# A change to a kernel

A Trainium2 kernel in raw Bass for eight cores. Each change is traced through the code before it is run; then its result is given, and at the end why.

## The inputs

From the reference program:

~~~python
kernel_name = 'mk_adaln_d1_jaxref_1024_43c8be'
def setup_inputs(seed: int = 0):
    np.random.seed(seed)
    _w = jnp.asarray
    def _L0_attn_setup():
        import jax, jax.numpy as jnp
        import numpy as np
        D_MODEL, N_HEADS, N_KV, HEAD_DIM, D_LAT = (1024, 8, 2, 128, 32)
        N_REP = N_HEADS // N_KV
        B, T = (2, 2048)
        key = jax.random.key(seed)
        ks = jax.random.split(key, 8)
        s = lambda fan_in: 1.0 / np.sqrt(fan_in)
        return {'x': jax.random.normal(ks[0], (B, T, D_MODEL), jnp.float32), 'wq': jax.random.normal(ks[1], (D_MODEL, N_HEADS * HEAD_DIM), jnp.float32) * s(D_MODEL), 'wk_down': jax.random.normal(ks[2], (D_MODEL, N_KV * D_LAT), jnp.float32) * s(D_MODEL), 'wv_down': jax.random.normal(ks[3], (D_MODEL, N_KV * D_LAT), jnp.float32) * s(D_MODEL), 'wk_up': jax.random.normal(ks[4], (D_LAT, HEAD_DIM), jnp.float32) * s(D_LAT), 'wv_up': jax.random.normal(ks[5], (D_LAT, HEAD_DIM), jnp.float32) * s(D_LAT), 'wo': jax.random.normal(ks[6], (N_HEADS * HEAD_DIM, D_MODEL), jnp.float32) * s(N_HEADS * HEAD_DIM)}
    _L0_attn_in = _L0_attn_setup()
    def _L0_ffn_setup():
        import jax, jax.numpy as jnp
        import numpy as np
        TOP_K = 2
        key = jax.random.key(seed)
        ks = jax.random.split(key, 8)
        B, T, D, H, E = (2, 2048, 1024, 512, 8)
        s = 1.0 / np.sqrt(D)
        return {'x': jax.random.normal(ks[0], (B, T, D), dtype=jnp.float32), 'W_g': jax.random.normal(ks[1], (D, E), dtype=jnp.float32) * s, 'W_gate': jax.random.normal(ks[2], (E, D, H), dtype=jnp.float32) * s, 'W_up': jax.random.normal(ks[3], (E, D, H), dtype=jnp.float32) * s, 'W_down': jax.random.normal(ks[4], (E, H, D), dtype=jnp.float32) * (1.0 / np.sqrt(H)), 'W_shared_gate': jax.random.normal(ks[5], (D, H), dtype=jnp.float32) * s, 'W_shared_up': jax.random.normal(ks[6], (D, H), dtype=jnp.float32) * s, 'W_shared_down': jax.random.normal(ks[7], (H, D), dtype=jnp.float32) * (1.0 / np.sqrt(H))}
    _L0_ffn_in = _L0_ffn_setup()
    _L0_c = _w((lambda *s: np.random.randn(*s).astype(np.float32) * 0.05)(8, 1024))
    _L0_wmod = _w((lambda *s: np.random.randn(*s).astype(np.float32) * 0.05)(1024, 6 * 1024) * (1024 ** -0.5))
    _d = {
        "L0_attn_x": _L0_attn_in["x"],
        "L0_attn_wq": _L0_attn_in["wq"],
        "L0_attn_wk_down": _L0_attn_in["wk_down"],
        "L0_attn_wv_down": _L0_attn_in["wv_down"],
        "L0_attn_wk_up": _L0_attn_in["wk_up"],
        "L0_attn_wv_up": _L0_attn_in["wv_up"],
        "L0_attn_wo": _L0_attn_in["wo"],
        "L0_ffn_W_g": _L0_ffn_in["W_g"],
        "L0_ffn_W_gate": _L0_ffn_in["W_gate"],
        "L0_ffn_W_up": _L0_ffn_in["W_up"],
        "L0_ffn_W_down": _L0_ffn_in["W_down"],
        "L0_ffn_W_shared_gate": _L0_ffn_in["W_shared_gate"],
        "L0_ffn_W_shared_up": _L0_ffn_in["W_shared_up"],
        "L0_ffn_W_shared_down": _L0_ffn_in["W_shared_down"],
        "L0_c": _L0_c,
        "L0_wmod": _L0_wmod,
    }
    _x0 = _d["L0_attn_x"]
    _d["L0_attn_x"] = jax.random.normal(jax.random.fold_in(jax.random.key(seed), 1), (8, 2048, 1024), dtype=_x0.dtype)
    del _x0
    return _d
~~~

## The kernel

This version passes the check below. Parts that the changes do not touch are left out, as marked.

~~~python
import numpy as np
import ml_dtypes
from contextlib import ExitStack
import concourse.bass as bass
import concourse.mybir as mybir
from concourse.bass_utils import run_bass_kernel_spmd
F32 = mybir.dt.float32
BF16 = mybir.dt.bfloat16
AX = mybir.AxisListType.X
ALU = mybir.AluOpType
ACT = mybir.ActivationFunctionType
T = 2048
# ... lines 13 to 28 left out
UNITS = [(c, p, j) for c in range(4) for p in range(4) for j in range(4 * c + 4)]
UNO = {u: n for n, u in enumerate(UNITS)}
NU = len(UNITS)
def units_to(c):
    return sum(4 * (4 * b + 4) for b in range(c))
def unit_span(u):
    c, p, j = UNITS[u]
# ... lines 36 to 87 left out
def attention(c):
    s = []
    for u in range(units_to(c), units_to(c + 1)):
        s.append(("u", u))
        for back in (3,):
            v = u - back
            if v >= 0 and UNITS[v][2] == 4 * UNITS[v][0] + 3:
                s.append(("nz", UNITS[v][0], UNITS[v][1]))
# ... lines 96 to 162 left out
def schedule():
# ... lines 164 to 194 left out
    s += [("pv", NU - 2), ("pv", NU - 1), ("nz", 3, 3), ("tail", 0), ("xt", 0)]
# ... lines 196 to 217 left out
        if x[0] in ("u", "tail"):
            new = 1 if x[0] == "u" else 2
            if new != phase:
                phase, n = new, 0
        if x[0] in ("wup", "wqt", "wqf", "mc", "mr", "wo", "tr", "kn", "qn", "out", "xr", "rt") or (x[0] == "pj" and x[3] == 0):
            at[x] = rings[phase][n % len(rings[phase])]
            n += 1
            if x[0] == "pj":
                for k in range(1, 4):
                    at[x[:3] + (k,)] = at[x]
    return at
def build_program():
    nc = bass.Bass("TRN2", target_bir_lowering=False, dynamic_dma_scratch_size=8192)
    dx = nc.dram_tensor("x", [T, D], F32, kind="ExternalInput")
    dwq = nc.dram_tensor("wq", [D, D], F32, kind="ExternalInput")
    dwkd = nc.dram_tensor("wk_down", [D, 64], F32, kind="ExternalInput")
    dwvd = nc.dram_tensor("wv_down", [D, 64], F32, kind="ExternalInput")
    dwku = nc.dram_tensor("wk_up", [LAT, 128], F32, kind="ExternalInput")
    dwvu = nc.dram_tensor("wv_up", [LAT, 128], F32, kind="ExternalInput")
    dwo = nc.dram_tensor("wo", [D, D], F32, kind="ExternalInput")
    dwg = nc.dram_tensor("w_g", [D, E], F32, kind="ExternalInput")
    dwgate = nc.dram_tensor("w_gate", [E, D, HE], F32, kind="ExternalInput")
    dwup = nc.dram_tensor("w_up", [E, D, HE], F32, kind="ExternalInput")
    dwdown = nc.dram_tensor("w_down", [E, HE, D], F32, kind="ExternalInput")
    dwsg = nc.dram_tensor("w_sg", [D, HE], F32, kind="ExternalInput")
    dwsu = nc.dram_tensor("w_su", [D, HE], F32, kind="ExternalInput")
    dwsd = nc.dram_tensor("w_sd", [HE, D], F32, kind="ExternalInput")
    dc_in = nc.dram_tensor("c_row", [D], F32, kind="ExternalInput")
    dwmod = nc.dram_tensor("wmod", [D, 6 * D], F32, kind="ExternalInput")
    d_h2 = nc.dram_tensor("h2_rows", [T, D], BF16, kind="Internal")
    dy = nc.dram_tensor("y", [T + 128, D], F32, kind="ExternalOutput")
    bf = ml_dtypes.bfloat16
    ii, jj = np.indices((128, 128))
    ob_np = np.zeros((128, 5, 8), np.float32)
    for p in range(4):
        ob_np[0:32, p, p] = 1.0
        ob_np[64:96, p, 4 + p] = 1.0
    ob_np[0:32, 4, 0:4] = 1.0
# ... lines 256 to 262 stand in the diff
    d_tri = nc.inline_tensor((ii < jj).astype(np.float32).astype(bf), name="c_tri")
    lane = np.arange(128, dtype=np.float32)
    minus = np.where((lane == 32) | (lane == 96), -1.0, 0.0)
    d_lane = nc.inline_tensor(np.stack([lane, T + lane, -(T + lane), -0.5 + 0 * lane, minus, 1e-30 + 0 * lane], 1)
                              .astype(np.float32), name="c_lane")
    ctx = ExitStack()
    with ctx:
        def sb(name, shape, dt):
            return nc.alloc_sbuf_tensor(name, shape, dt)
        def sem(name):
            return ctx.enter_context(nc.semaphore(name))
        base, _top = nc.bump_sbuf(220800)
        def at(name, shape, dt, off):
            return nc.alloc_sbuf_tensor_at(name, shape, dt, offset=base + off)
        w_q = [at("w_q%d" % q, [128, 7 * SLOT_ELEMS + 4 * HE], BF16, 4096 * q) for q in range(6)]
        def w_of(k, e):
            o = SLOT_ELEMS * phys(e) + HE * (k % 4)
            return w_q[k // 4][:, o:o + HE]
        def w_region(r):
            o = SLOT_ELEMS * (r // 6)
            return w_q[r % 6][:, o:o + 4 * HE]
        def every_fourth(rows, dc):
            o = 512 * (dc // 4)
            return rows[:, o:o + 512].rearrange("p (a u) -> p u a", u=4)[:, dc % 4, :]
        def low(name, shape, dt, page, off=0):
            return at(name, shape, dt, 4096 * (LOW + page) + off)
        def high(name, shape, dt, page, off=0):
            return at(name, shape, dt, 4096 * (UPP + PLACE.get(page, page)) + off)
        wm = low("wm", [128, 8, D], F32, 0)
        xr = low("xr", [128, NXR, D], F32, 8)
        hT = low("hT", [128, 8, 2 * D], BF16, 16)
        q_aug = high("q_aug", [128, 2, 2 * D], BF16, 0)
        k_aug = high("k_aug", [128, T], BF16, 2)
        va = high("va", [128, 16, 64], BF16, 3)
        ones32 = high("ones32", [128, 128], F32, 3, 2048)
        wupT = high("wupT", [128, 2, 32], BF16, 3, 2560)
        k2 = high("k2", [128, 512], BF16, 3, 2688)
        wq_aug = [high("wq_aug%d" % h, [128, 4, 4, 128], BF16, 4 + h) for h in range(2)]
        xTr = [high("xTr%d" % k, [128, NDC, 128], BF16, 4, 2048 * k) for k in range(2)]
# ... lines 302 to 307 left out
        masked = high("masked", [128, 128], BF16, 9, 3584)
# ... lines 309 to 343 left out
        identb = at("identb", [128, 128], BF16, 198656)
# ... lines 345 to 375 left out
        nb = at("nb", [128, 4, D], BF16, 212736)
        pT = at("pT", [128, 4, 2, 512], BF16, 200448)
        h_rows = [xg[:, 0, :], xg[:, 1, :]] + [high("h_rows%d" % k, [128, D], BF16, 0, 2048 * (k - 2))[:, :] for k in (2, 3)]
        y_rows = [yb[:, 0, :], yb[:, 1, :], high("y_rows2", [128, D], F32, 2)[:, :]]
        nln = at("nln", [8, 512], F32, 208640)
        bbf = at("bbf", [8, 512], BF16, 210688)
        rl = at("rl", [128, 512], F32, 208640)
        rr = at("rr", [128, 512], F32, 210688)
        sp = [ctx.enter_context(nc.psum_tensor("sp%d" % i, [128, 2, 512], F32)) for i in range(2)]
        ps = [sp[i // 2][:, i % 2, :] for i in range(4)]
        ps += [ctx.enter_context(nc.psum_tensor("ps%d" % i, [128, 512], F32))[:, :] for i in range(4, 8)]
        psb = [p.bitcast(BF16) for p in ps]
        d_const, d_id, d_c = sem("d_const"), sem("d_id"), sem("d_c")
        d_x = [sem("d_x%d" % k) for k in range(NXR)]
        d_mod = [sem("d_mod%d" % k) for k in range(8)]
        d_wup, d_kd, d_kv = sem("d_wup"), sem("d_kd"), sem("d_kv")
        d_wq = [sem("d_wq%d" % k) for k in range(8)]
        d_wo = [sem("d_wo%d" % k) for k in range(2)]
        d_bound = [sem("d_bound%d" % k) for k in range(2)]
        d_xw = [sem("d_xw%d" % k) for k in range(NX)]
        d_x1 = [sem("d_x1%d" % k) for k in range(NX)]
        d_h2w = [sem("d_h2w%d" % k) for k in range(2)]
        d_hg = [sem("d_hg%d" % k) for k in range(4)]
        d_yl = [sem("d_yl%d" % k) for k in range(4)]
        d_y = [sem("d_y%d" % k) for k in range(4)]
        d_xg = [sem("d_xg%d" % k) for k in range(2)]
        d_wsd = [sem("d_wsd%d" % k) for k in range(2)]
        d_ws, d_w7 = sem("d_ws"), sem("d_w7")
        d_wm = [sem("d_w_" + m) for m in ("gate", "up", "down")]
        d_sc = [sem("d_sc%d" % k) for k in range(2)]
        p_mod, p_wup = sem("p_mod"), sem("p_wup")
        p_wqt, p_wqm, p_wo, p_tr = sem("p_wqt"), sem("p_wqm"), sem("p_wo"), sem("p_tr")
        p_proj, p_nrm = sem("p_proj"), sem("p_nrm")
        p_s, p_pv, p_out = sem("p_s"), sem("p_pv"), sem("p_out")
        p_xr, p_rt, p_rank, p_map = sem("p_xr"), sem("p_rt"), sem("p_rank"), sem("p_map")
        p_xt, p_g, p_u, p_at, p_dn = sem("p_xt"), sem("p_g"), sem("p_u"), sem("p_at"), sem("p_dn")
        v_self, v_init = sem("v_self"), sem("v_init")
        p_row, v_row = sem("p_row"), sem("v_row")
        v_macc, v_mod, v_wup, v_wo = sem("v_macc"), sem("v_mod"), sem("v_wup"), sem("v_wo")
# ... lines 415 to 420 stand in the diff
        v_act, v_y = sem("v_act"), sem("v_y")
        a_c, a_n1, a_hT = sem("a_c"), sem("a_n1"), sem("a_hT")
        a_wqT, a_wq, a_proj, a_bd = sem("a_wqT"), sem("a_wq"), sem("a_proj"), sem("a_bd")
        a_exp, a_ln, a_rd, a_rexp, a_silu = sem("a_exp"), sem("a_ln"), sem("a_rd"), sem("a_rexp"), sem("a_silu")
        a_xt, a_aT, a_hot, a_xr = sem("a_xt"), sem("a_aT"), sem("a_hot"), sem("a_xr")
        g_rs1, g_rstd, g_n1 = sem("g_rs1"), sem("g_rstd"), sem("g_n1")
        g_wsd, g_part = sem("g_wsd"), sem("g_part")
        SCHED = schedule()
        XB = banks(SCHED)
        def y_place(t):
            return xw[ORDER[t] % NX][:, :] if ORDER[t] >= KEPT else y_rows[Y_AT[t]]
        def xr_done(i):
            return (v_xr, i + 1) if i < KEPT else (a_xr, i - KEPT + 1)
        def n1_done(i):
            return (a_n1, i + 1) if i < 4 else (g_n1, i - 3)
        def hT_at(dc, lo, w):
            c, o = lo // 512, 512 * (dc % 4) + lo % 512
            return hT[:, 2 * c + dc // 4, o:o + w]
        PROJ_DONE = {}
        for c in range(4):
            for n_, r in enumerate((4, 0, 2)):
                PROJ_DONE[(c, r)] = (a_proj, 3 * c + n_ + 1)
            for n_, r in enumerate((1, 3, 5)):
                PROJ_DONE[(c, r)] = (v_proj, 3 * c + n_ + 1)
        PRO = {4: 1, 0: 2, 1: 3, 2: 4, 3: 5, 5: 6}
        with nc.Block() as block:
            @block.sync
            def _(sync):
                wmod_k = dwmod.ap().rearrange("(p k) n -> k p n", k=8)
                def load_mod(m):
                    for k in range(8):
                        if m:
                            sync.wait_ge(v_macc, 8 * (m - 1) + k + 1)
                        sync.dma_start(out=wm[:, k, 0:D], in_=wmod_k[k, :, D * MCOL[m]:D * (MCOL[m] + 1)]
                                       ).then_inc(d_mod[k], 16)
                def load_x1(i):
                    if i >= NXR:
                        sync.wait_ge(*n1_done(i - NXR))
                    sync.dma_start(out=xr[:, i % NXR, 0:D], in_=dx[128 * i:128 * (i + 1), :]).then_inc(d_x[i % NXR], 16)
# ... lines 460 to 483 left out
                def load_h2(t):
# ... lines 485 to 487 left out
                    elif k < 2:
                        sync.wait_ge(p_pv, NU)
# ... lines 490 to 493 left out
                def load_y(t):
# ... lines 495 to 499 left out
                    else:
                        sync.wait_ge(p_pv, NU)
# ... lines 502 to 530 left out
            @block.gpsimd
            def _(gpsimd):
# ... lines 533 to 541 left out
                def factors(c):
                    gs = slice(4 * c, 4 * c + 4)
                    gpsimd.wait_ge(v_st, c + 1)
                    if c == 0:
                        gpsimd.wait_ge(d_const, 80)
                    gpsimd.tensor_tensor(st_l[:, gs, 2:3].rearrange("p a b -> p (a b)"),
                                         st_l[:, gs, 1:2].rearrange("p a b -> p (a b)"),
                                         lane_c[:, 3:4].to_broadcast([128, 4]), ALU.pow).then_inc(g_rs1, 1)
                    gpsimd.wait_ge(g_rs1, 2 * c + 1)
                    gpsimd.tensor_tensor(st_l[:, gs, 3:4], st_l[:, gs, 0:1], st_l[:, gs, 2:3],
                                         ALU.mult).then_inc(g_rs1, 1)
                def rstd(i):
                    gpsimd.wait_ge(v_mv, i + 1)
                    gpsimd.tensor_tensor(st_mv[:, i, 1:2], st_mv[:, i, 1:2], lane_c[:, 3:4], ALU.pow).then_inc(g_rstd, 1)
                def normalise1(i):
                    if i < 4:
                        return
                    gpsimd.wait_ge(g_rs1, 2 * (i // 4) + 2)
                    gpsimd.wait_ge(p_tr, 4 * (i // 4))
                    gpsimd.tensor_scalar(nb[:, i % 4, :], xr[:, i % NXR, 0:D], st_l[:, i, 2:3], st_l[:, i, 3:4],
                                         ALU.mult, ALU.add).then_inc(g_n1, 1)
                def fetch(region, e, q):
                    if q < 4:
                        side, src = q // 2, (dwsg, dwsu)[q // 2] if e == E else (dwgate, dwup)[q // 2][e]
                        rows = src.rearrange("(h p k) n -> h p k n", h=2, k=4)[q % 2]
                        dst = w_region(region).rearrange("p (k n) -> p k n", k=4)
                    else:
                        side = 2
                        rows = dwdown[e].rearrange("(c p) n -> p c n", p=128)[:, 2 * (q % 2):2 * (q % 2) + 2, :]
                        dst = w_region(region).rearrange("p (c n) -> p c n", c=2)
                    done = d_ws if e == E else d_w7 if e == 7 else d_wm[side]
                    gpsimd.dma_start(out=dst, in_=rows).then_inc(done, 16)
                def weights_last(q):
                    gpsimd.wait_ge(p_dn, 2 * NT)
                    fetch(q, 7, q)
                def weights(half, k):
                    region = UPP + PLACE.get(k, k) if half else k
                    if half == LOW:
                        if k < 8:
                            gpsimd.wait_ge(v_macc, 48)
                        elif k < 16:
                            gpsimd.wait_ge(*n1_done(k))
                        else:
                            gpsimd.wait_ge(p_proj, 6 * ((k - 16) // 2 + 1))
                    elif k == 0:
                        gpsimd.wait_ge(p_xt, 6)
                    elif k in (1, 9):
                        gpsimd.wait_ge(p_s, NU)
                    elif k == 2:
                        gpsimd.wait_ge(d_y[k], 16 * Y_USES[k])
                    elif k == 3:
                        gpsimd.wait_ge(p_pv, NU)
                    elif k in (4, 5, 22):
                        gpsimd.wait_ge(p_map, 4)
                    elif k in (7, 10):
                        gpsimd.wait_ge(p_out, 2 * NT)
                    elif k == 11:
                        gpsimd.wait_ge(v_h2, NT)
                    elif k in (6, 14):
                        gpsimd.wait_ge(p_row, 8)
                    elif k in (8, 23):
                        gpsimd.wait_ge(v_tab, 1)
                    elif k in (12, 13):
                        gpsimd.wait_ge(g_wsd, 8)
                        gpsimd.wait_ge(v_row, 8)
                    elif k == 15:
                        gpsimd.wait_ge(p_wup, 1)
                    elif k == 16:
                        gpsimd.wait_ge(v_kvb, 1)
                    elif k == 17:
                        gpsimd.wait_ge(p_mod, 2)
                    elif k in (18, 19, 20, 21):
                        gpsimd.wait_ge(d_x1[k - 18], 16 * (NT // NX))
                    fetch(region, *held(region))
                def scale_wsd(n):
                    if n == 0:
                        gpsimd.wait_ge(v_macc, 48)
                        gpsimd.wait_ge(v_row, 8)
                    gpsimd.wait_ge(d_wsd[n % 2], 16 * (n // 2 + 1))
                    cols = slice(512 * (n % 2), 512 * (n % 2 + 1))
                    gpsimd.tensor_tensor(w_of(16 + n, E), wsd_in[n % 2][:], gbv[:, cols],
                                         ALU.mult).then_inc(g_wsd, 1)
                def weight_parts(q):
                    gpsimd.wait_ge(v_hot, q + 1)
                    hot = r_map[q % 2][:, :, 2, :]
                    for k in range(3):
                        part = r_hi[:, k, 8 * q:8 * q + 8, None].to_broadcast([128, 8, NR])
                        gpsimd.tensor_tensor(r_map[q % 2][:, :, 3 + k, :], hot, part, ALU.mult).then_inc(g_part, 1)
                def gather(t):
# ... lines 631 to 677 left out
            @block.tensor
            def _(pe):
# ... lines 680 to 692 left out
                def wq_transpose(dc):
# ... lines 694 to 696 left out
                    for h in range(8):
                        t = pe.transpose(psb[b][:, 128 * h:128 * (h + 1)],
                                         wq_in[dc // 2][:, D * (dc % 2) + 128 * h:D * (dc % 2) + 128 * (h + 1)], identb[:])
# ... lines 700 to 728 left out
                def wo_fold(grp, dch):
# ... lines 730 to 734 left out
                    for n, h in enumerate((2 * grp, 4 + 2 * grp, 2 * grp + 1, 5 + 2 * grp)):
                        t = pe.matmul(ps[b][32 * n:32 * n + 32, :], wupT[:, 1, :],
                                      wo_in[:, h // 2, D * (h % 2) + 512 * dch:D * (h % 2) + 512 * (dch + 1)],
                                      start=True, stop=True, skip_group_check=True)
                    t.then_inc(p_wo, 1)
                    freed[b] = (v_wo, 2 * grp + dch + 1)
                def norm_transpose(c, q):
# ... lines 742 to 745 left out
                    for u in range(2):
                        for i in range(4):
                            o = 512 * u + 128 * i
                            t = pe.transpose(psb[b][:, o:o + 128],
                                             nb[:, i, :].rearrange("p (a k) -> p k a", k=8)[:, 2 * q + u, :], identb[:])
# ... lines 751 to 763 left out
                        for dc in (2 * part, 2 * part + 1):
                            w = wkv_bf[:, dc, :] if r == 4 else wq_aug[dc // 4][:, dc % 4, r, :]
                            t = pe.matmul(ps[b], w, hT_at(dc, 512 * c, 512), start=(dc == 0), stop=(dc == NDC - 1))
                    else:
                        for dc in range(NDC):
                            t = pe.matmul(ps[b][:, 64 * part:64 * (part + 1)], hT_at(dc, 512 * c + 128 * part, 128),
                                          wv_bf[:, dc, :], start=(dc == 0), stop=(dc == NDC - 1))
                    if part == 3:
                        t.then_inc(p_proj, 1)
                        freed[b] = PROJ_DONE[(c, r)]
                def k_norm(c):
                    pe.wait_ge(v_k2, c + 1)
                    if c == 0:
                        pe.wait_ge(d_const, 80)
                    b = XB[("kn", c)]
                    claim(b)
                    pe.matmul(ps[b][0:8, :], ob[:, 4, :], k2[:], start=True, stop=True).then_inc(p_nrm, 1)
                    freed[b] = (v_knm, 2 * c + 1)
                def q_norm(c):
                    pe.wait_ge(v_q2, c + 1)
                    b = XB[("qn", c)]
                    claim(b)
                    for p in range(4):
                        t = pe.matmul(ps[b][0:8, :], ob[:, p, :], q2[:, p, :], start=(p == 0), stop=(p == 3))
                    t.then_inc(p_nrm, 1)
                    freed[b] = (a_bd, 2 * c + 1)
                def scores(u):
                    c, p, j = UNITS[u]
                    lo, w = unit_span(u)
                    if u == units_to(c):
                        for k in range(2):
                            pe.wait_ge(d_bound[k], 16 * (c + 1))
                        pe.wait_ge(a_proj, 3 * (c + 1))
                        pe.wait_ge(v_proj, 3 * (c + 1))
                    for hh in range(2):
                        claim(2 * (u % 2) + hh)
                    q0 = D * p // 2 + lo % 512
                    for hh in range(2):
                        dst = sp[u % 2][:, hh, 0:w]
# ... lines 803 to 812 stand in the diff
                def values(u):
                    c, p, j = UNITS[u]
# ... lines 815 to 821 stand in the diff
                        lhsT = va[:, j, 32 * n:32 * (n + 1)] if n < 2 else onesb[:, 0:32]
                        t = pe.matmul(ps[zb][32 * n:32 * (n + 1), o:o + w], lhsT, pT[:, u % 4, n % 2, 0:w],
                                      start=(j == 0), stop=(j == 4 * c + 3), skip_group_check=True)
                    t.then_inc(p_pv, 1)
                    if j == 4 * c + 3:
                        freed[zb] = (v_z, 4 * c + p + 1)
                def out(i, dch):
                    pe.wait_ge(v_z, 4 * (i // 4 + 1))
                    if i == 0:
                        pe.wait_ge(v_wo, 4)
                    b = XB[("out", i, dch)]
                    claim(b)
                    for pk in range(2):
                        t = pe.matmul(ps[b], z_sb[pk][:, 128 * i:128 * (i + 1)],
                                      wo_pk[:, pk, 512 * dch:512 * (dch + 1)], start=(pk == 0), stop=(pk == 1))
                    t.then_inc(p_out, 1)
                    freed[b] = (v_x1, 2 * i + dch + 1)
                def router_transpose(i):
                    pe.wait_ge(v_h2, i + 1)
                    b = XB[("xr", i)]
                    claim(b)
                    for dc in range(NDC):
                        m = pe.transpose(psb[b][:, 128 * dc:128 * (dc + 1)],
                                         every_fourth(h2o[:, i % 2, :], dc), identb[:])
                    m.then_inc(p_xr, 1)
                    freed[b] = xr_done(i)
                def router(i):
                    pe.wait_ge(*xr_done(i))
                    b = XB[("rt", i)]
                    claim(b)
                    for dc in range(NDC):
                        t = pe.matmul(ps[b][:, 0:8], xTr[i % 2][:, dc, :], wg_bf[:, dc, :],
                                      start=(dc == 0), stop=(dc == NDC - 1))
                    t.then_inc(p_rt, 1)
                    freed[b] = (v_lg, i + 1)
                def rank():
                    pe.wait_ge(v_top, 1)
                    claim(3)
# ... lines 860 to 862 left out
                    for n in range(2, NT + 1):
                        pe.matmul(ps[3][:, E * n:end], onesb[:], cols[:, E:E + end - E * n],
                                  start=False, stop=False, skip_group_check=True)
# ... lines 866 to 881 left out
                def x_transpose(t):
# ... lines 883 to 889 left out
                    for dc in range(NDC):
                        m = pe.transpose(psb[4][:, 128 * dc:128 * (dc + 1)], every_fourth(rows, dc), identb[:])
# ... lines 892 to 941 left out
                def act_transpose(t):
                    pe.wait_ge(v_act, t + 1)
                    claim(5)
                    for hc in range(4):
                        m = pe.transpose(psb[5][:, 128 * hc:128 * (hc + 1)], act_s[:, 128 * hc:128 * (hc + 1)],
                                         identb[:])
# ... lines 948 to 962 left out
                for item in SCHED:
# ... lines 964 to 988 left out
                    elif kind == "pv":
# ... lines 990 to 1010 left out
            @block.vector
            def _(vec):
# ... lines 1013 to 1017 left out
                def mod_sum(m, k):
                    vec.wait_ge(d_mod[k], 16 * (m + 1))
                    if k == 0:
# ... lines 1021 to 1028 left out
                        t = vec.tensor_scalar(acc[m][:], wm[:, k, 0:D], c_si32[:, k:k + 1], None, ALU.mult)
                    else:
                        vec.wait_ge(v_macc, 8 * m + k)
                        t = vec.scalar_tensor_tensor(acc[m][:], wm[:, k, 0:D], c_si32[:, k:k + 1], acc[m][:],
                                                     ALU.mult, ALU.add)
# ... lines 1034 to 1046 left out
                def mod_rows(m, dch):
# ... lines 1048 to 1054 left out
                    if m in (2, 5):
                        if dch:
                            vec.wait_ge(v_row, 2 * (m - 2) + 1)
                        then(vec.tensor_scalar(rsg[:, :], row, 0.0, 2.0, ALU.is_ge, ALU.mult))
                        then(vec.scalar_tensor_tensor(rfac[:, :], rsg[:, :], -1.0, row, ALU.add, ALU.mult))
                        then(vec.tensor_scalar_max(rfac[:, :], rfac[:, :], 0.25))
                        vec.scalar_tensor_tensor(gbv[:, cols], rsg[:, :], -1.0, rfac[:, :], ALU.add,
                                                 ALU.mult).then_inc(v_row, 1)
# ... lines 1063 to 1066 left out
                def wo_fold(grp, dch):
# ... lines 1068 to 1070 left out
                    vec.tensor_tensor(wo_pk[:, grp, cols], ps[XB[("wo", grp, dch)]], gbv[:, cols], ALU.mult).then_inc(v_wo, 1)
# ... lines 1072 to 1080 left out
                def hT_copy(c, q):
                    if c == 0:
                        vec.wait_ge(v_mod, 2)
                    dc = 2 * q + 1
                    vec.wait_ge(p_tr, 4 * c + q + 1)
                    vec.wait_ge(a_hT, 4 * c + q + 1)
                    vec.tensor_scalar(hT_at(dc, 512 * c, 512), psb[XB[("tr", c, q)]][:, 512:1024], ca_col[:, dc:dc + 1],
                                      sa_col[:, dc:dc + 1], ALU.mult, ALU.add).then_inc(v_hT, 1)
                def q_slot(c, r):
                    return q_aug[:, c % 2, 512 * r:512 * (r + 1)]
                def project(c, r):
                    if r not in (1, 3, 5):
                        return
                    vec.wait_ge(p_proj, 6 * c + PRO[r])
                    bank = ps[XB[("pj", c, r, 3)]]
                    if r < 4:
                        if c >= 2:
                            vec.wait_ge(p_s, units_to(c - 1))
                        t = vec.tensor_copy(q_slot(c, r), bank)
                    else:
                        t = vec.tensor_copy(va[:, 4 * c:4 * c + 4, :].rearrange("p a n -> p (a n)"), bank[:, 0:256])
                    t.then_inc(v_proj, 1)
                def k_square(c):
                    vec.wait_ge(a_proj, 3 * c + 1)
                    if c:
                        vec.wait_ge(p_nrm, 2 * c)
                    ks = k_aug[:, 512 * c:512 * (c + 1)]
                    vec.tensor_tensor(k2[:], ks, ks, ALU.mult).then_inc(v_k2, 1)
                def q_square(c):
                    vec.wait_ge(a_proj, 3 * c + 3)
                    vec.wait_ge(v_proj, 3 * c + 2)
                    if c == 0:
                        vec.wait_ge(p_wqt, 8)
                    else:
                        vec.wait_ge(p_nrm, 2 * c)
                    qs = q_aug[:, c % 2, 0:T]
                    vec.tensor_tensor(q2[:].rearrange("p a b -> p (a b)"), qs, qs, ALU.mult).then_inc(v_q2, 1)
                def k_norm(c):
                    vec.wait_ge(p_nrm, 2 * c + 1)
                    if c == 0:
                        vec.wait_ge(d_const, 80)
# ... lines 1122 to 1127 stand in the diff
                        vec.wait_ge(p_wqt, 8)
                    ro = 64 * (p % 2)
                    vec.tensor_tensor(z_sb[p // 2][ro:ro + 64, 512 * c:512 * (c + 1)], ps[4 + p % 2][0:64, :],
                                      rr[64:128, :], ALU.mult).then_inc(v_z, 1)
                def out(i, dch):
                    if dch == 0:
                        vec.wait_ge(d_xw[i % NX], 16 * (i // NX + 1))
                    cols = slice(512 * dch, 512 * (dch + 1))
                    vec.wait_ge(p_out, 2 * i + dch + 1)
                    vec.tensor_tensor(xw[i % NX][:, cols], xw[i % NX][:, cols], ps[XB[("out", i, dch)]],
                                      ALU.add).then_inc(v_x1, 1)
                def stat(i):
                    vec.wait_ge(v_x1, 2 * (i + 1))
                    vec.bn_stats(st_bn[:, i % 2, 0, :], xw[i % NX][:, 0:512])
                    then(vec.bn_stats(st_bn[:, i % 2, 1, :], xw[i % NX][:, 512:1024]))
                    then(vec.bn_aggr(st_mv[:, i, :], st_bn[:, i % 2, :, :].rearrange("p a b -> p (a b)")))
                    vec.tensor_scalar_add(st_mv[:, i, 1:2], st_mv[:, i, 1:2], EPS).then_inc(v_mv, 1)
                def normalise(i):
                    if i == 0:
                        vec.wait_ge(v_row, 6)
                        vec.wait_ge(p_nrm, 8)
                        vec.wait_ge(p_proj, 24)
                    else:
                        vec.wait_ge(v_h2, i)
                    vec.wait_ge(v_mv, i + 1)
                    vec.scalar_tensor_tensor(lnt[:], xw[i % NX][:], st_mv[:, i, 0:1], ca1[:], ALU.subtract,
                                             ALU.mult).then_inc(v_ln, 1)
                    if i >= 2:
                        vec.wait_ge(d_h2w[i % 2], 16 * (i // 2))
                        vec.wait_ge(p_xr, i - 1)
                    vec.wait_ge(v_ln, i + 1)
                    vec.wait_ge(g_rstd, i + 1)
                    vec.scalar_tensor_tensor(h2o[:, i % 2, :], lnt[:], st_mv[:, i, 1:2], sab[:], ALU.mult,
                                             ALU.add).then_inc(v_h2, 1)
                def router_copy(i):
                    vec.wait_ge(p_xr, i + 1)
                    if i == 0:
                        vec.wait_ge(p_proj, 24)
# ... lines 1166 to 1171 left out
                def per_tile(v):
                    return v[:, :, None].to_broadcast([128, NT, E])
# ... lines 1174 to 1179 left out
                def pick(k):
# ... lines 1181 to 1183 left out
                    then(vec.tensor_tensor(r_v[:], r_v[:], e8[:, None, :].to_broadcast([128, NT, E]), ALU.mult))
                    then(vec.tensor_reduce(r_n[:], r_v[:], AX, ALU.min))
                    then(vec.tensor_tensor(sel[:], r_v[:], per_tile(r_n[:]), ALU.is_equal))
                def top_one():
# ... lines 1188 to 1192 left out
                    then(vec.tensor_tensor(r_p[:], r_p[:], per_tile(r_m[:]), ALU.mult))
                    pick(0)
                def top_two():
                    then(vec.scalar_tensor_tensor(r_p[:], r_s1[:], -2.0, r_p[:], ALU.mult, ALU.add))
# ... lines 1197 to 1205 left out
                def expert_starts():
# ... lines 1207 to 1209 left out
                    then(vec.tensor_tensor(r_gt[:], tiles[:, :, None].to_broadcast([128, E, 16]),
                                           iota[:, None, 0:16].to_broadcast([128, E, 16]), ALU.is_gt))
                    then(vec.reduce_sum(tiles, r_gt[:], axis=AX))
                    then(vec.tensor_tensor(r_lt[:], iota[:, None, 0:E].to_broadcast([128, E, E]),
                                           iota[:, 0:E, None].to_broadcast([128, E, E]), ALU.is_lt))
                    then(vec.tensor_tensor(r_lt[:], r_lt[:], tiles[:, None, :].to_broadcast([128, E, E]), ALU.mult))
                    then(vec.reduce_sum(first, r_lt[:], axis=AX))
                    then(vec.tensor_tensor(last, first, tiles, ALU.add))
                def token_slots():
                    first = r_cnt[:, 1, :]
                    vec.scalar_tensor_tensor(r_slot[:], first[:, None, :].to_broadcast([128, NT, E]), 128.0,
                                             ps[3][:, 0:E * NT].rearrange("p (a b) -> p a b", b=E),
                                             ALU.mult, ALU.add).then_inc(v_slot, 1)
                    vec.wait_ge(v_slot, 1)
                    for k, sel in enumerate((r_s1, r_s2)):
                        then(vec.tensor_tensor(sel[:], sel[:], r_slot[:], ALU.mult))
# ... lines 1226 to 1231 left out
                def one_hots(q):
# ... lines 1233 to 1240 left out
                    vec.tensor_tensor(r_map[b][:, :, 2, :], r_tf[:, part, None].to_broadcast([128, 8, NR]),
                                      iota[:, None, 0:NR].to_broadcast([128, 8, NR]), ALU.is_equal).then_inc(v_hot, 1)
                    vec.tensor_tensor(r_col[b][:], r_rf[:, part, None].to_broadcast([128, 8, 128]),
                                      iota[:, None, :].to_broadcast([128, 8, 128]), ALU.is_equal)
                    vec.wait_ge(v_hot, q + 1)
                    vec.tensor_tensor(r_map[b][:, :, 1, :], r_map[b][:, :, 2, :],
                                      iota[:, 8 * b:8 * b + 8, None].to_broadcast([128, 8, NR]),
                                      ALU.mult).then_inc(v_col, 1)
                def slot_tables():
# ... lines 1250 to 1252 left out
                    then(vec.scalar_tensor_tensor(r_tok[:], r_mp[:, 1, :], 128.0, r_mp[:, 0, :], ALU.mult, ALU.add))
                    vec.tensor_copy(idx_g[:], r_tok[:])
                    then(vec.tensor_scalar(r_pad[:], r_mp[:, 2, :], lane_c[:, 2:3], lane_c[:, 1:2],
                                           ALU.mult, ALU.add))
                    then(vec.tensor_tensor(r_pad[:], r_pad[:], r_tok[:], ALU.add))
                    vec.tensor_scalar_mul(idx_s[:, 0, :], r_pad[:], 2.0)
                    then(vec.tensor_scalar(idx_s[:, 1, :], r_pad[:], 2.0, 1.0, ALU.mult, ALU.add))
                    then(vec.tensor_tensor(r_pad[:], r_mp[:, 3, :], r_mp[:, 4, :], ALU.add))
                    vec.tensor_tensor(w_slot[:], r_pad[:], r_mp[:, 5, :], ALU.add)
                    then(vec.tensor_tensor(r_eg[:], last[:, None, :].to_broadcast([128, NR, E]),
                                           iota[:, 0:NR, None].to_broadcast([128, NR, E]), ALU.is_le))
                    then(vec.reduce_sum(r_ex[:, 0, :], r_eg[:], axis=AX))
                    then(vec.tensor_scalar(r_ex[:, 1, :], r_ex[:, 0, :], float(E - 1), -float(8 * SLOT_ELEMS),
                                           ALU.is_ge, ALU.mult))
                    then(vec.tensor_scalar(r_ex[:, 2, :], r_ex[:, 0, :], float(E - 1), 1.0, ALU.min, ALU.add))
                    then(vec.scalar_tensor_tensor(r_ex[:, 0, :], r_ex[:, 2, :], float(SLOT_ELEMS), r_ex[:, 1, :],
                                                  ALU.mult, ALU.add))
                    vec.tensor_copy(w_addr[:], r_ex[:, 0, :]).then_inc(v_tab, 1)
                def gated(t):
# ... lines 1272 to 1275 left out
                    vec.tensor_tensor(act_s[:], ps[1][:, :], silu_s[:], ALU.mult).then_inc(v_act, 1)
                def down(t):
# ... lines 1278 to 1284 left out
                    for dch in range(2):
                        cols = slice(512 * dch, 512 * (dch + 1))
                        if r > 1:
                            vec.wait_ge(d_sc[dch], 16 * (r - 1))
                        vec.wait_ge(p_dn, 2 * t + dch + 1)
                        if t < NT:
                            row = y_place(t)[:, cols]
                            vec.tensor_tensor(row, row, ps[6 + dch][:, :], ALU.add).then_inc(v_y, 1)
                        else:
                            vec.scalar_tensor_tensor(yb[:, t % 2, cols], ps[6 + dch][:, :], w_slot[:, r:r + 1],
                                                     gbv[:, cols], ALU.mult, ALU.mult).then_inc(v_y, 1)
                vec.memset(ones32[:], 1.0)
                vec.memset(onesb[:], 1.0)
                vec.memset(wq_aug[0][:], 0.0)
                vec.memset(wq_aug[1][:], 0.0).then_inc(v_init, 1)
                then(vec.memset(wkv_bf[:], 0.0))
                vec.wait_ge(d_kd, 16)
                for g in range(2):
                    t = vec.tensor_copy(wkv_bf[:, :, 64 * g:64 * g + 32], wk_in[:, :, 32 * g:32 * g + 32])
                t.then_inc(v_kvb, 1)
                for item in SCHED:
                    kind, n = item[0], item[1]
                    if kind == "ma":
                        mod_sum(n, item[2])
                    elif kind == "wup":
                        wup()
                    elif kind == "mc":
                        mod_columns(n)
                    elif kind == "mr":
                        mod_rows(n, item[2])
                    elif kind == "wo":
                        wo_fold(n, item[2])
                    elif kind == "st":
                        stats(n)
                    elif kind == "tr":
                        hT_copy(n, item[2])
                    elif kind == "pj" and item[3] == 3:
                        project(n, item[2])
                    elif kind == "k2":
                        k_square(n)
                    elif kind == "q2":
# ... lines 1326 to 1331 stand in the diff
                        out(n, item[2])
                    elif kind == "stat":
                        stat(n)
                    elif kind == "n":
                        normalise(n)
                    elif kind == "xr" and n < KEPT:
                        router_copy(n)
                    elif kind == "rt":
                        logits(n)
                    elif kind == "s_a":
                        top_sub()
                    elif kind == "s_b":
                        (top_one, top_two)[n]()
                    elif kind == "s_d":
                        (split_weights, expert_starts, token_slots)[n]()
                    elif kind == "hot":
                        one_hots(n)
                    elif kind == "s_f":
                        slot_tables()
                    elif kind == "u2":
                        gated(n)
                    elif kind == "dn":
                        down(n)
            @block.scalar
            def _(act):
                act.dma_start(out=c_sb[:], in_=dc_in.ap().rearrange("(p k) -> p k", k=8)).then_inc(d_c, 16)
                act.dma_start(out=wku_s[:, 0, :], in_=dwku[:, :]).then_inc(d_wup, 16)
                act.dma_start(out=wku_s[:, 1, :], in_=dwvu[:, :]).then_inc(d_wup, 16)
                act.dma_start(out=ident32[:], in_=d_ident32[:, :]).then_inc(d_id, 16)
                act.dma_start(out=identb[:], in_=d_identb[:, :]).then_inc(d_id, 16)
                act.dma_start(out=lane_c[:], in_=d_lane[:, :]).then_inc(d_const, 16)
                act.dma_start(out=ob[:].rearrange("p a b -> p (a b)"), in_=d_ob[:, :]).then_inc(d_const, 16)
                act.dma_start(out=masked[:], in_=d_mask[:, :]).then_inc(d_const, 16)
                act.dma_start(out=iota[:], in_=d_iota[:, :]).then_inc(d_const, 16)
                act.dma_start(out=tri[:], in_=d_tri[:, :]).then_inc(d_const, 16)
                act.wait_ge(d_c, 16)
                act.activation(c_si32[:], c_sb[:], ACT.Silu).then_inc(a_c, 1)
                def wq_copy(dc):
# ... lines 1370 to 1392 left out
                def project(c, r):
# ... lines 1394 to 1397 left out
                    if r == 4:
                        if c == 0:
                            act.wait_ge(d_const, 80)
# ... lines 1401 to 1420 left out
                def exponent(u):
# ... lines 1422 to 1425 left out
                    act.activation(pT[:, u % 4, :, 0:w], sp[u % 2][:, :, 0:w], ACT.Exp).then_inc(a_exp, 1)
# ... lines 1427 to 1445 left out
                def x_copy(t):
                    act.wait_ge(p_xt, t + 1)
                    if t < 2:
                        act.wait_ge(p_pv, NU)
# ... lines 1450 to 1499 left out
def kernel(**inputs):
    nc = _get_program()
    f32 = lambda a: np.ascontiguousarray(np.asarray(a, dtype=np.float32))
# ... lines 1503 to 1521 left out
    for core in range(8):
        m = dict(shared)
        m["x"] = np.ascontiguousarray(x[core])
        m["c_row"] = np.ascontiguousarray(c[core])
        in_maps.append(m)
    res = run_bass_kernel_spmd(nc, in_maps, core_ids=list(range(8)))
    return np.stack([res.results[i]["y"][:T] for i in range(8)], axis=0)
~~~

## The check

Each version is built for the chip and then run in the instruction-level simulator with its race detector on. The run must end, and the outputs must be finite and agree with the reference within bounds. A version can fail by a data race, a semaphore race, a deadlock, NaN or inf, wrong values, a read of memory that it has not written, or a refusal by the build. The simulator fills memory that was never written with NaN and refuses most reads of bytes that still belong to an earlier tile.

## Change 1, to the kernel above

~~~diff
--- before.py
+++ after.py
@@ -256,7 +256,7 @@
     ob_np[64:96, 4, 4:8] = 1.0
     ob_np = ob_np.reshape(128, 40)
     d_ident32 = nc.inline_tensor(np.eye(128, dtype=np.float32), name="c_ident32")
-    d_mask = nc.inline_tensor(np.where(jj >= ii, 0.0, -30000.0).astype(np.float32).astype(bf), name="c_mask")
+    d_mask = nc.inline_tensor(np.where(jj >= ii, 1.0, 0.0).astype(np.float32).astype(bf), name="c_mask")
     d_ob = nc.inline_tensor(ob_np.astype(bf), name="c_ob")
     d_identb = nc.inline_tensor(np.eye(128, dtype=np.float32).astype(bf), name="c_identb")
     d_iota = nc.inline_tensor(jj.astype(np.float32).astype(bf), name="c_iota")
@@ -415,6 +415,7 @@
         v_st, v_hT, v_proj = sem("v_st"), sem("v_hT"), sem("v_proj")
         v_k2, v_knm, v_q2, v_kvb = sem("v_k2"), sem("v_knm"), sem("v_q2"), sem("v_kvb")
         v_z, v_x1, v_xr, v_h2 = sem("v_z"), sem("v_x1"), sem("v_xr"), sem("v_h2")
+        v_msk = sem("v_msk")
         v_mv, v_ln, v_lg = sem("v_mv"), sem("v_ln"), sem("v_lg")
         v_sub, v_top, v_hot, v_tab = sem("v_sub"), sem("v_top"), sem("v_hot"), sem("v_tab")
         v_slot, v_col = sem("v_slot"), sem("v_col")
@@ -803,10 +804,6 @@
                         rows = slice(64 * hh, 64 * hh + 64)
                         t = pe.matmul(dst, k_aug[rows, 128 * j:128 * (j + 1)], q_aug[rows, c % 2, q0:q0 + w],
                                       start=True, stop=True)
-                    if j >= 4 * c:
-                        for hh in range(2):
-                            t = pe.matmul(sp[u % 2][:, hh, 0:128], identb[:], masked[:], start=False, stop=True,
-                                          skip_group_check=True)
                     t.then_inc(p_s, 1)
                     for hh in range(2):
                         freed[2 * (u % 2) + hh] = (a_exp, u + 1)
@@ -815,7 +812,10 @@
                     lo, w = unit_span(u)
                     zb = 4 + p % 2
                     o = lo - 512 * c
-                    pe.wait_ge(a_exp, u + 1)
+                    if j >= 4 * c:
+                        pe.wait_ge(v_msk, 16 * c + 4 * p + j - 4 * c + 1)
+                    else:
+                        pe.wait_ge(a_exp, u + 1)
                     if j == 0:
                         claim(zb)
                     for n in range(4):
@@ -1122,6 +1122,16 @@
                     vec.reduce_max(knm[:, 0, c:c + 1], ps[XB[("kn", c)]][0:8, :], axis=AX).then_inc(v_knm, 1)
                     vec.wait_ge(v_knm, 2 * c + 1)
                     vec.reduce_max(knm[:, 1, c:c + 1], knm[:, 0, 0:c + 1], axis=AX).then_inc(v_knm, 1)
+                def triangle(u):
+                    c, p, j = UNITS[u]
+                    if j < 4 * c:
+                        return
+                    vec.wait_ge(a_exp, u + 1)
+                    if u == 0:
+                        vec.wait_ge(d_const, 80)
+                    block = pT[:, u % 4, :, 0:128]
+                    vec.tensor_tensor(block, block, masked[:, None, :].to_broadcast([128, 2, 128]),
+                                      ALU.mult).then_inc(v_msk, 1)
                 def divide(c, p):
                     vec.wait_ge(a_rd, 4 * c + p + 1)
                     if c == 0 and p == 0:
@@ -1326,6 +1336,10 @@
                         q_square(n)
                     elif kind == "kn":
                         k_norm(n)
+                    elif kind == "u" and n:
+                        triangle(n - 1)
+                    elif kind == "pv" and n == NU - 2:
+                        triangle(NU - 1)
                     elif kind == "nz":
                         divide(n, item[2])
                     elif kind == "out":
~~~

### Trace

1. The hunks, in order.
   - `d_mask` becomes 1.0/0.0 where it was 0.0/-30000. Shape [128,128] bf16 is unchanged.
   - A new semaphore `v_msk`.
   - `scores(u)`: the two accumulating mask matmuls (`identb`, `masked`) into `sp[u % 2]` go.
   - `values(u)`: diagonal units wait on `v_msk`, the others still on `a_exp`.
   - New vector function `triangle(u)`: multiplies `pT[:, u % 4, :, 0:128]` by `masked`, in place.
   - Dispatch: `triangle(n - 1)` at `("u", n)` for n>0, and `triangle(NU - 1)` at `("pv", NU - 2)`.

2. Mask values. Partition ii is the key and column jj the query. `jj >= ii` gives 1, so a query keeps keys up to itself. The old matmul added to `sp[u % 2][:, hh, 0:128]`, and the new multiply acts on `pT` columns 0:128 of the same unit, which come from those `sp` columns through `ACT.Exp`. The row sums (`onesb[:, 0:32]` for n>=2) read the same `pT`, so denominators are masked too. Both 1 and 0 are exact in bf16.

3. Can the exponent of an unmasked upper-triangle score overflow, so that inf times 0 gives NaN? `k_norm(c)` takes `reduce_max` over `knm[:, 0, 0:c + 1]`, the key norms of all blocks through c, and the diagonal unit's keys j <= 4c+3 are within them. `d_bound` is awaited in `scores` at each chunk start. The lines that build the bound are left out, but its maximum includes the keys that used to be masked, so the printed lines show no unbounded score. No finding.

4. The removed matmuls. They were `start=False`; the remaining ones are `start=True, stop=True`, one per bank (`sp[u%2][:, 0]` and `[:, 1]`). `t` is now the hh=1 matmul and carries `p_s`. The two use different 64-row groups, yet the Trainium skill's TensorE page says MATMULs start and complete in program order, so one increment on the last is enough. They write separate banks. Closed.

5. `v_msk` counts. Diagonal units per (c,p) are four, so 16 per chunk. The first, u=0 (0,0,0), needs 1. (1,0,4) needs 16+0+0+1=17, and chunk 0 has given 16. (2,1,9) needs 32+4+1+1=38: 32 from chunks 0 and 1, 4 from p=0, j=8 gives 37, j=9 gives 38. The last, (3,3,15), needs 48+12+3+1=64. NU = 4*(4+8+12+16)=160. `triangle` runs on the one vector queue in unit order, so the values match.

6. Does vector reach every triangle, and in time? `("u", n)` for n=1..159 gives units 0..158, and `("pv", 158)` gives 159. The attention values end with `("pv", NU-2), ("pv", NU-1)`, so values trail scores by two units at the end. Triangle(158) sits at `("u", 159)`, before `("pv", 158)`, and triangle(159) at `("pv", 158)`, before `("pv", 159)`. Divide for unit u-3 stands after `("u", u)`, by which time triangle(u-1) has been issued. Triangle(u-1) itself waits for `a_exp >= u`, the exponent of an already scheduled unit. No cycle appears. The inner pv placement is left out.

7. Reuse of `pT`. Exponent(u+4) writes slot u%4; its waits are left out. Values(u) now follows `v_msk`, which follows the in-place write, so a wait on `p_pv` covers the triangle as well. The first read of `masked` is covered by `d_const` 80, all five constant DMAs counted.

8. Legality. The output and both inputs are bf16 in SBUF at partition 0, so the quadrant hang condition does not arise. The broadcast of `masked[:, None, :]` to [128,2,128] matches the [128,2,128] block. The local name `block` shadows the outer one inside the function only. One added semaphore; no memory grows.

9. Who may overwrite `masked`, now that its reader has moved from TensorE to VectorE? `masked = high("masked", [128, 128], BF16, 9, 3584)` occupies bytes 3584..3839 of upper page 9. `high` uses `UPP + PLACE.get(page, page)`, and `weights(half, k)` uses `UPP + PLACE.get(k, k)`, so k=9 is the same page. `w_region(r)` takes 4*HE bf16 elements from `w_q[r % 6]`. With HE=512 that is 4096 bytes, a whole page, so the fetch covers `masked`.

10. Which wait guards that fetch? `elif k in (1, 9): gpsimd.wait_ge(p_s, NU)`. In the old code the last reader of `masked` was a matmul of scores(159), followed by the `p_s` increment to 160, so the wait covered it. Now the readers include triangle(159), which waits `a_exp >= 160`; that exponent itself needs scores(159), that is `p_s = 160`. The last read of `masked` therefore always comes after the event that releases the DMA. Triangle(158) may be late as well.

11. Could another wait order them? The diff touches no gpsimd line. Page 3's `p_pv >= NU`, or an earlier `rstd(15)` on `v_mv`, would order page 9 if gpsimd met it first; the order of the weight calls is left out. The printed guard for page 9 is the weakest sufficient event for the old readers, grouped with page 1 (`q_aug`, last read by scores). That grouping suggests these pages are fetched as soon as scores end, ahead of pages waiting on `p_pv`. On the printed lines nothing joins triangle(159) to the page 9 DMA.

12. Effect of the overlap: the DMA writes weights over the 0/1 mask while VectorE may still read it for units 158 and 159. The race detector sees a vector read and a DMA write of the same SBUF bytes without order. Wrong values in the last rows could follow, but the race report comes first.

13. Weighing. Counts, masking arithmetic, dispatch order and operand rules close. The stale release condition `p_s >= NU` for page 9 does not close: `masked` gained a later reader and its guard did not move. The forecast is a data race on `masked` between `triangle(NU - 1)` and `weights(UPP, 9)`; the remaining doubt is an unseen earlier gpsimd wait.

Verdict before the run: it fails with a data race (chance of passing: 13 in 100).

### Result

The version failed with a data race.

~~~text
RaceCondition: Single-core race (core 0)
WRITE(w_q3_46) without proper synchronization with prior op READ(masked_74) which is DVE instruction #381, but this WRITE is only synchronized with DVE instructions through #379. The current op is SDMA packets on SWDGE queue 0 (qPoolDynamic) engines 0,1,2,3,4,5,6,7,8,9,10,11,12,13,14,15 (#48 on engine 0).
Prior Instruction I-9890 : DVE TensorTensor out=[dt.bfloat16@pT_153_set+2048:[[4096, 128], [512, 2], [1, 128]]] in=[dt.bfloat16@pT_153_set+2048:[[4096, 128], [512, 2], [1, 128]], dt.bfloat16@masked_74_set:[[128, 128], [0, 2], [1, 128]]] op=AluOpType.mult  update:S[v_msk]++1
Current Instruction I-684 :  PL DMACopy out=[dt.bfloat16@w_q3_46_set+61440:[[88064, 128], [1, 2048]]] in=[dt.float32@w_up_set+2359296:[[2048, 128], [1, 2048]]] queue=qPoolDynamic mode=Copy oob_is_err=True cce_op=AluOpType.bypass single_packet=False ant_dge_precooked=False  update:S[d_w_up]+=16
~~~

## Trying a fix

Steps 9 to 11 found this fault. Offset 2048 of `pT` is slot 2, so the `masked` read is `triangle(158)`; offset 61440 of `w_q3` is region 33, the page holding `masked`. Its fetch needs `v_msk` at 64, while `p_s` stays for the page's other data.

~~~diff
--- before.py
+++ after.py
@@ -589,4 +589,6 @@
                     elif k in (1, 9):
                         gpsimd.wait_ge(p_s, NU)
+                        if k == 9:
+                            gpsimd.wait_ge(v_msk, 64)
                     elif k == 2:
                         gpsimd.wait_ge(d_y[k], 16 * Y_USES[k])
~~~

There are 64 diagonal units, and the last increment comes from `triangle(159)`, so the fetch follows every read of `masked`. The count is reachable and no memory is added. The new risk is a deadlock: if left-out gpsimd code fetches page 9 before an `rstd` that VectorE needs ahead of `triangle(159)`, both queues stop. `p_s` at 160 already puts that fetch near the end of attention, so this looks unlikely. Chance of passing: 86 in 100.

The patched version passed the check.

The pass confirms that a fetch of page 9 held until `v_msk` reaches 64 is ordered after the mask reads, and that this wait does not deadlock in the simulator; the patched version was not run on a chip. The patch cures the fault; the added wait also holds whatever follows it on the gpsimd queue. "for the page's other data" guesses at left-out lines.

## Why change 1 failed

The deciding rule comes from the code: a region may be overwritten only by a write that is ordered after its last reader, here by a wait. Before the change the mask matmuls came ahead of the increment in `t.then_inc(p_s, 1)`, so the old guard followed every use of the mask. A chip lacks the order too. The Trainium skill's overview calls unsynced concurrent access to the same memory a real hazard; corrupted mask values are possible, not run.

The trace in hindsight. Steps 9 to 11 decided it. The forecast in step 13 names `triangle(NU - 1)`, while the reported read is that of unit 158, the one step 10 said may be late as well. The counts hold on recount: 17, 38, 64, and NU = 160. The doubt about an unseen earlier gpsimd wait is settled: nothing ordered the write after that read. Step 11 guessed that page 9 is fetched ahead of pages that wait on `p_pv`; the order of the calls is left out. Steps 3, 6 and 7 also rested partly on left-out lines (the bound, the placement of the inner values, the waits of `exponent`); the patched version's pass speaks for them in the simulator only.

To carry over. When a change adds or moves a reader of a buffer, find every later write to the same bytes, under other names too, and check that it is ordered after the new reader.
